# A change to a kernel

A Trainium2 kernel in Tile. Each change is traced through the code before it is run; then its result is given, and at the end why.

## The inputs

The reference program's inputs, by name, type and shape:

~~~text
x: float32 [16, 512, 512]
ctx_768: float32 [16, 120, 384]
g_xattn: float32 [1]
g_ffn: float32 [1]
L0_xattn_Wq: float32 [512, 512]
L0_xattn_bq: float32 [512]
L0_xattn_Wk: float32 [384, 512]
L0_xattn_bk: float32 [512]
L0_xattn_Wv: float32 [384, 512]
L0_xattn_bv: float32 [512]
L0_xattn_Wo: float32 [512, 512]
L0_xattn_bo: float32 [512]
L0_ffn_weight_q: int8 [512, 512]
L0_ffn_weight_scale: float32 [512]
L0_ffn_bias: float32 [512]
~~~

## The kernel

This version passes the check below. Lines that stand in the diff are not repeated here, as marked.

~~~python
from contextlib import ExitStack
import concourse.bass as bass
import concourse.tile as tile
from concourse import mybir, bass_isa
from concourse.masks import make_identity
from concourse._compat import with_exitstack
FP = mybir.dt.float32
HP = mybir.dt.float16
I8 = mybir.dt.int8
I32 = mybir.dt.int32
AF = mybir.ActivationFunctionType
ALU = mybir.AluOpType
AX = mybir.AxisListType
PSUM = bass.MemoryType.PSUM
B, S, D, DC, KV = 16, 512, 512, 384, 120
NS = S // 128
NJ = 4
NG = 4
# ... lines 19 to 24 stand in the diff
def flamingo(ctx, tc, x, y, g_x, g_f, Wq, bq, Wk, bk, Wv, bv, Wo, bo, w8, wsc, fb, out):
# ... lines 26 to 36 stand in the diff
    ps_s = ctx.enter_context(tc.tile_pool(name="ps_s", bufs=1, space=PSUM))
    ps_o = ctx.enter_context(tc.tile_pool(name="ps_o", bufs=1, space=PSUM))
    ps_g = ctx.enter_context(tc.tile_pool(name="ps_g", bufs=4, space=PSUM))
    x_v = x.rearrange("b (p s) d -> b p s d", s=NS)
    o_v = out.rearrange("b (p s) d -> b p s d", s=NS)
    xt = {}
    def load_x(b):
        xt[b] = xp.tile([128, NS, D], FP, tag="x", name=f"x{b}")
        sp.dma_start(out=xt[b], in_=x_v[b])
    load_x(0)
    wf_q = [pp.tile([128, 2, D], FP, tag="P", name=f"wfq{i}") for i in range(2)]
    for i in range(2):
        act.dma_start(out=wf_q[i], in_=Wq[256 * i : 256 * i + 256, :].rearrange("(c p) n -> p c n", p=128))
    bias3 = cp.tile([128, 3, NJ], FP)
    for i, v in enumerate((bq, bk, bv)):
        act.dma_start(out=bias3[:, i, :], in_=v.rearrange("(j p) -> p j", p=128))
    gates = cp.tile([128, 2], FP)
    act.dma_start(out=gates[:, 0:1], in_=g_x.partition_broadcast(128))
    act.dma_start(out=gates[:, 1:2], in_=g_f.partition_broadcast(128))
    tg = cp.tile([128, 2], FP)
    act.activation(tg, gates, AF.Tanh)
    mhalf = cp.tile([128, NS], FP)
    pool.memset(mhalf, -0.5)
    magic = cp.tile([128, 1], FP)
    pool.memset(magic, MAGIC)
    ident = cp.tile([128, 128], HP)
    make_identity(nc, ident)
    sel = cp.tile([KV, NG, 32], FP)
    pool.memset(sel, 0.0)
# ... lines 66 to 76 stand in the diff
    part = cp.tile([128, 8], FP)
    def amax(dst, src, ax):
        dve.tensor_reduce(dst, src, ax, ALU.max, apply_absolute_value=True)
    for i in range(2):
        amax(part[:, i : i + 1], wf_q[i], AX.XY)
    dve.tensor_tensor(stat[:, 0:1], part[:, 0:1], part[:, 1:2], ALU.max)
    amax(stat[:, 1:2], bias3[:, 0, :], AX.X)
    pool.partition_all_reduce(sall[:, 0:2], stat[:, 0:2], 128, bass_isa.ReduceOp.max)
    def pow2(dst, src):
        dve.tensor_scalar(dst, src, 1e-12, None, ALU.max)
        dve.tensor_single_scalar(dst.bitcast(I32), dst.bitcast(I32), EXPMASK, ALU.bitwise_and)
    tq = cp.tile([128, 1], FP)
    dve.scalar_tensor_tensor(tq, sall[:, 1:2], 1.0 / 512, sall[:, 0:1], ALU.mult, ALU.add)
    p_q = cp.tile([128, 1], FP)
    pow2(p_q, tq)
    s_q = cp.tile([128, 1], FP)
    dve.reciprocal(s_q, p_q)
    dve.tensor_scalar(s_q, s_q, 8.0, None, ALU.mult)
    bq4 = cp.tile([128, NJ], FP)
    dve.tensor_scalar(bq4, bias3[:, 0, :], s_q, 4.0, ALU.mult, ALU.mult)
    w_q = cp.tile([128, 2, CQ, D], HP)
    w_k = cp.tile([128, 2, CK, D], HP)
    w_v = cp.tile([128, 2, CK, D], HP)
    w_o = cp.tile([128, 2, CQ, D], HP)
    def split(wt, c0, n, src, s):
        act.activation(wt[:, 0, c0 : c0 + n, :], src, AF.Copy, scale=s)
        dve.scalar_tensor_tensor(
            wt[:, 1, c0 : c0 + n, :], src, s, wt[:, 0, c0 : c0 + n, :], ALU.mult, ALU.subtract
        )
    for i in range(2):
        split(w_q, 2 * i, 2, wf_q[i], s_q)
    y_f = y.rearrange("b k d -> (b k d)").rearrange("(p f) -> p f", p=128)
    NYF = B * KV * DC // 128
    yp = cp.tile([128, 6], FP)
    for i in range(6):
        yt = qsp.tile([128, NYF // 6], FP, tag="qs", name=f"ys{i}")
        sp.dma_start(out=yt, in_=y_f[:, i * (NYF // 6) : (i + 1) * (NYF // 6)])
        amax(yp[:, i : i + 1], yt, AX.X)
    amax(stat[:, 7:8], yp, AX.X)
    def load_k(w, nm):
        ts = [pp.tile([128, 2, D], FP, tag="P", name=f"wf{nm}{i}") for i in range(2)]
        act.dma_start(out=ts[0], in_=w[0:256, :].rearrange("(c p) n -> p c n", p=128))
        act.dma_start(out=ts[1][:, 0:1, :], in_=w[256:384, :].rearrange("(c p) n -> p c n", p=128))
        return ts
    wf_k = load_k(Wk, "k")
    wf_v = load_k(Wv, "v")
    for i, ts in ((2, wf_k), (4, wf_v)):
        amax(part[:, i : i + 1], ts[0], AX.XY)
        amax(part[:, i + 1 : i + 2], ts[1][:, 0, :], AX.X)
        dve.tensor_tensor(stat[:, i : i + 1], part[:, i : i + 1], part[:, i + 1 : i + 2], ALU.max)
    amax(stat[:, 3:4], bias3[:, 1, :], AX.X)
    amax(stat[:, 5:6], bias3[:, 2, :], AX.X)
    wf_o = [hp.tile([128, 2, D], FP, tag=t, name=f"wfo{i}") for i, t in enumerate(("oh", "ol"))]
    for j in range(NJ):
        for i in range(2):
            act.dma_start(
                out=wf_o[i][32 * j : 32 * j + 32],
                in_=Wo[128 * j + 64 * i : 128 * j + 64 * i + 64, :].rearrange("(g d) n -> d g n", d=32),
            )
    for i in range(2):
        amax(part[:, i : i + 1], wf_o[i], AX.XY)
    dve.tensor_tensor(stat[:, 6:7], part[:, 0:1], part[:, 1:2], ALU.max)
    pool.partition_all_reduce(sall[:, 2:8], stat[:, 2:8], 128, bass_isa.ReduceOp.max)
    pv = cp.tile([128, 6], FP)
    dve.tensor_scalar(pv[:, 0:1], sall[:, 2:3], 1e-12, None, ALU.max)
    dve.tensor_scalar(pv[:, 1:2], sall[:, 4:5], 1e-12, None, ALU.max)
    dve.tensor_scalar(pv[:, 2:4], sall[:, 6:8], 1e-12, None, ALU.max)
    ay = cp.tile([128, 1], FP)
    dve.tensor_scalar(ay, sall[:, 7:8], float(DC), None, ALU.mult)
    dve.scalar_tensor_tensor(pv[:, 4:5], sall[:, 2:3], ay, sall[:, 3:4], ALU.mult, ALU.add)
    dve.scalar_tensor_tensor(pv[:, 5:6], sall[:, 4:5], ay, sall[:, 5:6], ALU.mult, ALU.add)
    pow2(pv, pv)
    iv = cp.tile([128, 6], FP)
    dve.reciprocal(iv, pv)
    s8 = cp.tile([128, 4], FP)
    dve.tensor_scalar(s8, iv[:, 0:4], 8.0, None, ALU.mult)
    s_y = s8[:, 3:4]
    py64 = cp.tile([128, 1], FP)
    dve.tensor_scalar(py64, pv[:, 3:4], 1.0 / 64, None, ALU.mult)
    s_k = cp.tile([128, 1], FP)
    dve.tensor_scalar(s_k, iv[:, 4:5], 2.0 ** 9, None, ALU.mult)
    c_k = cp.tile([128, 1], FP)
    dve.scalar_tensor_tensor(c_k, pv[:, 0:1], py64, s_k, ALU.mult, ALU.mult)
    c_v = cp.tile([128, 1], FP)
    dve.tensor_tensor(c_v, pv[:, 1:2], py64, ALU.mult)
    bks = cp.tile([128, NJ], FP)
    dve.tensor_scalar(bks, bias3[:, 1, :], s_k, None, ALU.mult)
    s_o = cp.tile([128, 1], FP)
    dve.tensor_scalar(s_o, iv[:, 5:6], 2.0 ** 13, None, ALU.mult)
    c_o = cp.tile([128, 1], FP)
    dve.scalar_tensor_tensor(c_o, pv[:, 5:6], 2.0 ** -16, pv[:, 2:3], ALU.mult, ALU.mult)
    dve.tensor_tensor(c_o, c_o, tg[:, 0:1], ALU.mult)
    e_s = cp.tile([128, 1], FP)
    dve.scalar_tensor_tensor(e_s, pv[:, 4:5], (32.0 ** -0.5) / (32.0 * 512.0), p_q, ALU.mult, ALU.mult)
    split(w_k, 0, 2, wf_k[0], s8[:, 0:1])
    split(w_k, 2, 1, wf_k[1][:, 0:1, :], s8[:, 0:1])
    split(w_v, 0, 2, wf_v[0], s8[:, 1:2])
    split(w_v, 2, 1, wf_v[1][:, 0:1, :], s8[:, 1:2])
    for i in range(2):
        split(w_o, 2 * i, 2, wf_o[i], s8[:, 2:3])
    bvb = cp.tile([KV, D], FP)
    act.dma_start(out=bvb, in_=bv.partition_broadcast(KV))
    bob = cp.tile([128, D], FP)
    act.dma_start(out=bob, in_=bo.partition_broadcast(128))
    wsg = cp.tile([128, D], FP)
    act.dma_start(out=wsg, in_=wsc.partition_broadcast(128))
    fbb = cp.tile([128, D], FP)
    act.dma_start(out=fbb, in_=fb.partition_broadcast(128))
    dve.tensor_scalar(bob, bob, tg[:, 0:1], None, ALU.mult)
    dve.tensor_scalar(wsg, wsg, tg[:, 1:2], None, ALU.mult)
    dve.tensor_scalar(fbb, fbb, tg[:, 1:2], None, ALU.mult)
    w8t = pp.tile([128, CQ * D // 4], I32, tag="P", name="w8t")
    act.dma_start(out=w8t.rearrange("p (c n) -> p c n", c=CQ), in_=w8.rearrange("(c p) n -> p c n", p=128))
    w8h = pp.tile([128, CQ * D], HP, tag="P", name="w8h")
    pool.tensor_copy(w8h, w8t.bitcast(I8))
# ... lines 192 to 268 stand in the diff
                for c in range(CK):
                    for (wi, yi) in ((0, 0), (0, 1), (1, 0)):
                        pe.matmul(
                            pk[:, j, :], w_k[:, wi, c, 128 * j : 128 * j + 128], yT[:, yi, c, 0:KV],
# ... lines 273 to 295 stand in the diff
                    pe.matmul(
# ... lines 297 to 515 stand in the diff
    "L0_ffn_weight_scale", "L0_ffn_bias",
]
def build(nc, args):
    with tile.TileContext(nc) as tc, tc.manual_schedule():
        flamingo(tc, *args)
def kernel(**inputs):
    import numpy as _np
    import concourse.bacc as _bacc
    from concourse.bass_utils import run_bass_kernel_spmd as _run
    nc = _bacc.Bacc("TRN2", target_bir_lowering=False, num_devices=1)
    arrays, args = {}, []
    for name in _INS:
        a = _np.ascontiguousarray(inputs[name])
        if a.dtype.itemsize == 1:
            a = a.view(_np.int32)
        arrays[f"in_{name}_dram"] = a
        args.append(
            nc.dram_tensor(f"in_{name}_dram", a.shape, mybir.dt.from_np(a.dtype), kind="ExternalInput").ap()
        )
    args.append(nc.dram_tensor("out_0_dram", (B, S, D), FP, kind="ExternalOutput").ap())
    build(nc, args)
    r = _run(nc, [arrays], core_ids=[0])
    return r.results[0]["out_0_dram"]
~~~

## The check

Each version is built for the chip and then run in the instruction-level simulator with its race detector on. The run must end, and the outputs must be finite and agree with the reference within bounds. A version can fail by a data race, a semaphore race, a deadlock, NaN or inf, wrong values, a read of memory that it has not written, or a refusal by the build. The simulator fills memory that was never written with NaN and refuses most reads of bytes that still belong to an earlier tile. Tile gives a tile its slot at its first write; tiles of one tag take their slots in the order in which the code first writes them, while other ready work may be reordered; a deadlock over slots is found when the kernel is built.

## Change 1, to the kernel above

~~~diff
--- before.py
+++ after.py
@@ -19,6 +19,10 @@
 CQ = D // 128
 CK = DC // 128
 MAGIC = 12582912.0
+PERIOD = 44.0
+XBUFS = 5
+QSBUFS = 4
+XQ_SHARED = False
 MSH = 2.0 ** -15
 EXPMASK = 0x7F800000
 @with_exitstack
@@ -26,11 +30,11 @@
     nc = tc.nc
     act, dve, pool, pe, sp = nc.scalar, nc.vector, nc.gpsimd, nc.tensor, nc.sync
     cp = ctx.enter_context(tc.tile_pool(name="const", bufs=1))
-    xp = ctx.enter_context(tc.tile_pool(name="xp", bufs=4))
+    xp = ctx.enter_context(tc.tile_pool(name="xp", bufs=XBUFS))
     fp = ctx.enter_context(tc.tile_pool(name="fp", bufs=2))
     ffp = ctx.enter_context(tc.tile_pool(name="ffp", bufs=4))
     hp = ctx.enter_context(tc.tile_pool(name="hp", bufs=1))
-    qsp = ctx.enter_context(tc.tile_pool(name="qsp", bufs=6))
+    qsp = ctx.enter_context(tc.tile_pool(name="qsp", bufs=QSBUFS))
     pp = ctx.enter_context(tc.tile_pool(name="pp", bufs=4))
     op = ctx.enter_context(tc.tile_pool(name="op", bufs=4))
     sm = ctx.enter_context(tc.tile_pool(name="sm", bufs=3))
@@ -66,11 +70,11 @@
     for g in range(NG):
         pool.memset(sel[:, g].rearrange("p (a b) -> p a b", b=NG)[:, :, g : g + 1], 1.0)
     ks = [cp.tile([97, NG, NJ, KV], HP, name=f"ks{i}") for i in range(2)]
-    kd = [cp.tile([128, NJ, NG, KV], HP, name=f"kd{i}") for i in range(2)]
+    kd = cp.tile([128, NJ, NG, KV], HP)
+    pool.memset(kd, 0.0)
     yhl = cp.tile([128, 2, DC], HP)
     for i in range(2):
         pool.memset(ks[i][96:97], -(2.0 ** 15))
-        pool.memset(kd[i], 0.0)
     pool.memset(yhl, 0.0)
     stat = cp.tile([128, 8], FP)
     sall = cp.tile([128, 8], FP)
@@ -192,77 +196,85 @@
     w_f = cp.tile([128, CQ * CQ, 128], HP)
     sp.dma_start_transpose(w_f, w8h)
     w_fv = w_f.rearrange("p (o i) n -> p i o n", i=CQ)
+    plan = []
+    def at(t, f, *args):
+        plan.append((t, len(plan), f, args))
     def rstd_of(mv, tagp):
-        ve = sm.tile([128, NS], FP, tag=tagp + "ve")
+        ve = sm.tile([128, NS], FP, tag=tagp + "ve", name="ve")
         pool.tensor_scalar(ve, mv[:, :, 1], 1e-5, None, ALU.add)
-        r0 = sm.tile([128, NS], FP, tag=tagp + "r0")
+        r0 = sm.tile([128, NS], FP, tag=tagp + "r0", name="r0")
         pool.tensor_tensor(r0, ve, mhalf, ALU.pow)
-        t = sm.tile([128, NS], FP, tag=tagp + "t")
+        t = sm.tile([128, NS], FP, tag=tagp + "t", name="t")
         pool.tensor_tensor(t, r0, r0, ALU.mult)
         pool.tensor_tensor(t, t, ve, ALU.mult)
         pool.tensor_scalar(t, t, -0.5, 1.5, ALU.mult, ALU.add)
         return r0, t
-    xT = {}
-    def stage_A(b):
-        st = sm.tile([128, NS, 6], FP, tag="st1", name="st1")
-        mv = sm.tile([128, NS, 2], FP, tag="mv1", name="mv1")
-        r4 = sm.tile([128, NS], FP, tag="r4", name="r4")
+    xT, V, QS, qhl, OT = {}, {}, {}, {}, {}
+    def plan_A(b, T):
         box = {}
-        items = []
         def stats(s):
-            def f():
-                dve.bn_stats(st[:, s, :], xt[b][:, s, :])
-                dve.bn_aggr(mv[:, s, :], st[:, s, :])
-            return f
-        def scal():
-            for k in ("xh", "xl"):
-                box[k] = hp.tile([128, NS, D], HP, tag=k, name=k)
-            r0, t = rstd_of(mv, "a")
-            dve.scalar_tensor_tensor(r4, r0, 4.0, t, ALU.mult, ALU.mult)
+            if s == 0:
+                box["st"] = sm.tile([128, NS, 6], FP, tag="st1", name="st1")
+                box["mv"] = sm.tile([128, NS, 2], FP, tag="mv1", name="mv1")
+            dve.bn_stats(box["st"][:, s, :], xt[b][:, s, :])
+            dve.bn_aggr(box["mv"][:, s, :], box["st"][:, s, :])
+        def scal1():
+            box["rt"] = rstd_of(box["mv"], "a")
+        def scal2():
+            box["r4"] = sm.tile([128, NS], FP, tag="r4", name="r4")
+            dve.scalar_tensor_tensor(box["r4"], box["rt"][0], 4.0, box["rt"][1], ALU.mult, ALU.mult)
         def norm(s):
-            def f():
-                xf = ffp.tile([128, D], FP, tag="f", name="xf")
-                dve.tensor_scalar(
-                    xf, xt[b][:, s, :], mv[:, s, 0:1], r4[:, s : s + 1], ALU.subtract, ALU.mult
-                )
-                xh, xl = box["xh"], box["xl"]
-                act.activation(xh[:, s, :], xf, AF.Copy)
-                pool.tensor_tensor(xl[:, s, :], xf, xh[:, s, :], ALU.subtract)
-                pool.tensor_tensor(xt[b][:, s, :], xt[b][:, s, :], bob, ALU.add)
-            return f
+            box["xf", s] = ffp.tile([128, D], FP, tag="f", name="xf")
+            dve.tensor_scalar(
+                box["xf", s], xt[b][:, s, :], box["mv"][:, s, 0:1], box["r4"][:, s : s + 1],
+                ALU.subtract, ALU.mult,
+            )
+        def high(s):
+            if s == 0:
+                box["xh"] = hp.tile([128, NS, D], HP, tag="xh", name="xh")
+            act.activation(box["xh"][:, s, :], box["xf", s], AF.Copy)
+        def low(s):
+            if s == 0:
+                box["xl"] = hp.tile([128, NS, D], HP, tag="xl", name="xl")
+            pool.tensor_tensor(box["xl"][:, s, :], box["xf", s], box["xh"][:, s, :], ALU.subtract)
+        def addb(s):
+            pool.tensor_tensor(xt[b][:, s, :], xt[b][:, s, :], bob, ALU.add)
+        def tr(i):
+            t = hp.tile([128, NS * CQ, 128], HP, tag=f"xT{i}", name=f"xT{i}")
+            sp.dma_start_transpose(t, box[("xh", "xl")[i]].rearrange("p s d -> p (s d)"))
+            xT[b, i] = t.rearrange("d (s c) p -> d c s p", c=CQ)
+        if b:
+            at(T - 66, load_x, b)
+        for s in range(NS):
+            at(T - 60 + s, stats, s)
+        at(T - 55.9, scal1)
+        at(T - 54.5, scal2)
+        for s in range(NS):
+            at(T - 54 + 2.5 * s, norm, s)
+            at(T - 53.4 + 2.5 * s, high, s)
+            at(T - 52.7 + 2.5 * s, low, s)
+            at(T - 22 + 3 * s, addb, s)
+        at(T - 44.5, tr, 0)
+        at(T - 43.5, tr, 1)
+    def plan_K(b, T):
+        i = b % 2
+        box = {}
+        def ld():
+            box["y"] = hp.tile([KV, DC], FP, tag="y", name="yt")
+            sp.dma_start(out=box["y"], in_=y[b])
+        def yhigh():
+            act.activation(yhl[0:KV, 0, :], box["y"], AF.Copy, scale=s_y[0:KV])
+        def ylow():
+            dve.scalar_tensor_tensor(
+                yhl[0:KV, 1, :], box["y"], s_y[0:KV], yhl[0:KV, 0, :], ALU.mult, ALU.subtract
+            )
         def tr():
-            t = [hp.tile([128, NS * CQ, 128], HP, tag=f"xT{i}", name=f"xT{i}") for i in range(2)]
-            sp.dma_start_transpose(t[0], box["xh"].rearrange("p s d -> p (s d)"))
-            sp.dma_start_transpose(t[1], box["xl"].rearrange("p s d -> p (s d)"))
-            xT[b] = [v.rearrange("d (s c) p -> d c s p", c=CQ) for v in t]
-        for s in range(NS):
-            items.append((b - 1.55 + 0.05 * s, stats(s)))
-        items.append((b - 1.36, scal))
-        for s in range(NS):
-            items.append((b - 1.34 + 0.08 * s, norm(s)))
-        items.append((b - 1.0, tr))
-        return items
-    V = {}
-    kst = {}
-    def stage_K(b):
-        i = b % 2
-        def ld():
-            yt = hp.tile([KV, DC], FP, tag="y", name="yt")
-            sp.dma_start(out=yt, in_=y[b])
-            kst["y", b] = yt
-        def sp_():
-            yt = kst["y", b]
-            act.activation(yhl[0:KV, 0, :], yt, AF.Copy, scale=s_y[0:KV])
-            dve.scalar_tensor_tensor(
-                yhl[0:KV, 1, :], yt, s_y[0:KV], yhl[0:KV, 0, :], ALU.mult, ALU.subtract
-            )
-            yT = hp.tile([128, 2, CK, 128], HP, tag="yT", name="yT")
+            box["yT"] = hp.tile([128, 2, CK, 128], HP, tag="yT", name="yT")
             sp.dma_start_transpose(
-                yT.rearrange("d h c p -> d (h c) p"), yhl.rearrange("p h d -> p (h d)")
-            )
-            kst["yT", b] = yT
+                box["yT"].rearrange("d h c p -> d (h c) p"), yhl.rearrange("p h d -> p (h d)")
+            )
         def kproj():
-            yT = kst["yT", b]
+            yT = box["yT"]
             pk = ps_g.tile([128, NJ, KV], FP, tag="g", name="pk")
             for j in range(NJ):
                 n = 0
@@ -273,23 +285,30 @@
                             start=n == 0, stop=n == 3 * CK - 1,
                         )
                         n += 1
-            kf = hp.tile([128, NJ, KV], FP, tag="kf", name="kf")
+            box["pk"] = pk
+        def kfull():
+            box["kf"] = hp.tile([128, NJ, KV], FP, tag="kf", name="kf")
             dve.scalar_tensor_tensor(
-                kf, pk, c_k, bks.unsqueeze(2).to_broadcast([128, NJ, KV]), ALU.mult, ALU.add
-            )
-            kh = hp.tile([128, NJ, KV], HP, tag="kh", name="kh")
-            act.activation(kh, kf, AF.Copy)
-            kl = hp.tile([128, NJ, KV], HP, tag="kl", name="kl")
-            pool.tensor_tensor(kl, kf, kh, ALU.subtract)
-            for g in range(NG):
-                r = slice(32 * g, 32 * g + 32)
-                sp.dma_start(out=kd[i][r, :, g, :], in_=kh[r])
-                sp.dma_start(out=ks[i][0:32, g], in_=kh[r])
-                sp.dma_start(out=ks[i][32:64, g], in_=kh[r])
-                sp.dma_start(out=ks[i][64:96, g], in_=kl[r])
+                box["kf"], box["pk"], c_k, bks.unsqueeze(2).to_broadcast([128, NJ, KV]),
+                ALU.mult, ALU.add,
+            )
+        def khigh():
+            box["kh"] = hp.tile([128, NJ, KV], HP, tag="kh", name="kh")
+            act.activation(box["kh"], box["kf"], AF.Copy)
+        def klow():
+            box["kl"] = hp.tile([128, NJ, KV], HP, tag="kl", name="kl")
+            pool.tensor_tensor(box["kl"], box["kf"], box["kh"], ALU.subtract)
+        def dkd(g):
+            r = slice(32 * g, 32 * g + 32)
+            sp.dma_start(out=kd[r, :, g, :], in_=box["kh"][r])
+        def dks(g):
+            r = slice(32 * g, 32 * g + 32)
+            sp.dma_start(out=ks[i][0:32, g], in_=box["kh"][r])
+            sp.dma_start(out=ks[i][32:64, g], in_=box["kh"][r])
+            sp.dma_start(out=ks[i][64:96, g], in_=box["kl"][r])
         def vproj():
-            yT = kst["yT", b]
-            pvv = ps_g.tile([KV, D], FP, tag="g", name="pvv")
+            yT = box["yT"]
+            box["pv"] = pvv = ps_g.tile([KV, D], FP, tag="g", name="pvv")
             n = 0
             for c in range(CK):
                 for (yi, wi) in ((0, 0), (0, 1), (1, 0)):
@@ -297,219 +316,231 @@
                         pvv, yT[:, yi, c, 0:KV], w_v[:, wi, c, :], start=n == 0, stop=n == 3 * CK - 1
                     )
                     n += 1
+        def vfull():
             V[b] = fp.tile([KV, D], FP, tag="V", name="V")
-            dve.scalar_tensor_tensor(V[b], pvv, c_v[0:KV], bvb, ALU.mult, ALU.add)
-        return [(b - 2.0, ld), (b - 1.5, sp_), (b - 1.05, kproj), (b - 0.3, vproj)]
-    QS = {}
-    qhl = {}
-    def stage_Q(b):
-        items = []
-        qh = fp.tile([128, NJ, S], HP, tag="qh", name="qh")
-        ql = hp.tile([128, NJ, S], HP, tag="xl", name="ql")
-        qhl[b] = qh
+            dve.scalar_tensor_tensor(V[b], box["pv"], c_v[0:KV], bvb, ALU.mult, ALU.add)
+        at(T - 72, ld)
+        at(T - 58, yhigh)
+        at(T - 57, ylow)
+        at(T - 56, tr)
+        at(T - 52, kproj)
+        at(T - 49.8, kfull)
+        at(T - 49, khigh)
+        at(T - 48.4, klow)
+        for g in range(NG):
+            at(T - 48.3 + 0.7 * g, dkd, g)
+            at(T - 42 + 2 * g, dks, g)
+        at(T - 14, vproj)
+        at(T - 11.5, vfull)
+    def plan_Q(b, T):
+        box = {}
         def proj(j):
-            def f():
-                pq = ps_g.tile([128, S], FP, tag="g", name="pq")
-                n = 0
-                for c in range(CQ):
-                    for (wi, xi) in ((0, 0), (0, 1), (1, 0)):
-                        pe.matmul(
-                            pq.rearrange("p (s t) -> p s t", t=128),
-                            w_q[:, wi, c, 128 * j : 128 * j + 128], xT[b][xi][:, c],
-                            start=n == 0, stop=n == 3 * CQ - 1,
-                        )
-                        n += 1
-                act.activation(qh[:, j, :], pq, AF.Identity, bias=bq4[:, j : j + 1])
-                dve.scalar_tensor_tensor(
-                    ql[:, j, :], pq, bq4[:, j : j + 1], qh[:, j, :], ALU.add, ALU.subtract
-                )
-            return f
-        def stack():
-            for g in range(NG):
-                t = qsp.tile([97, NJ, S], HP, tag="qs", name=f"qs{b}_{g}")
-                QS[b, g] = t
-                r = slice(32 * g, 32 * g + 32)
-                sp.dma_start(out=t[0:32], in_=qh[r])
-                sp.dma_start(out=t[32:64], in_=ql[r])
-                sp.dma_start(out=t[64:96], in_=qh[r])
+            box["p", j] = pq = ps_g.tile([128, S], FP, tag="g", name="pq")
+            n = 0
+            for c in range(CQ):
+                for (wi, xi) in ((0, 0), (0, 1), (1, 0)):
+                    pe.matmul(
+                        pq.rearrange("p (s t) -> p s t", t=128),
+                        w_q[:, wi, c, 128 * j : 128 * j + 128], xT[b, xi][:, c],
+                        start=n == 0, stop=n == 3 * CQ - 1,
+                    )
+                    n += 1
+        def high(j):
+            if j == 0:
+                qhl[b] = fp.tile([128, NJ, S], HP, tag="qh", name="qh")
+            act.activation(qhl[b][:, j, :], box["p", j], AF.Identity, bias=bq4[:, j : j + 1])
+        def low(j):
+            if j == 0:
+                box["ql"] = hp.tile([128, NJ, S], HP, tag="xl", name="ql")
+            dve.scalar_tensor_tensor(
+                box["ql"][:, j, :], box["p", j], bq4[:, j : j + 1], qhl[b][:, j, :],
+                ALU.add, ALU.subtract,
+            )
+        def stack(g):
+            t = qsp.tile([97, NJ, S], HP, tag="qs", name=f"qs{b}_{g}")
+            QS[b, g] = t
+            r = slice(32 * g, 32 * g + 32)
+            sp.dma_start(out=t[0:32], in_=qhl[b][r])
+            sp.dma_start(out=t[32:64], in_=box["ql"][r])
+            sp.dma_start(out=t[64:96], in_=qhl[b][r])
+        def mx(j, s):
+            box["m", j, s] = pm = ps_g.tile([128, NG, KV], FP, tag="g", name="pm")
+            pe.matmul(pm, qhl[b][:, j, 128 * s : 128 * s + 128], kd[:, j], start=True, stop=True)
+        def red(j, s):
+            if j == 0 and s == 0:
+                box["M"] = sm.tile([128, NS, NG, NJ], FP, tag="M", name="M")
+            dve.tensor_reduce(box["M"][:, s, :, j], box["m", j, s], AX.X, ALU.max)
+        def mh():
+            box["Mh"] = sm.tile([128, NS, NG * NJ], HP, tag="Mh", name="Mh")
+            dve.tensor_scalar(box["Mh"], box["M"].rearrange("p s g j -> p s (g j)"), MSH, None, ALU.mult)
+        def mt():
+            box["pmt"] = pmt = ps_g.tile([16, S], FP, tag="g", name="pmt")
+            for s in range(NS):
+                pe.matmul(pmt[:, 128 * s : 128 * s + 128], box["Mh"][:, s, :], ident, start=True, stop=True)
+        def me():
+            box["mT"] = hp.tile([16, S], HP, tag="mT", name="mT")
+            act.activation(box["mT"], box["pmt"], AF.Copy)
+        def row(g):
+            sp.dma_start(out=QS[b, g][96:97], in_=box["mT"][4 * g : 4 * g + 4, :])
         for j in range(NJ):
-            items.append((b - 0.9 + 0.14 * j, proj(j)))
-        items.append((b - 0.45, stack))
-        return items
-    def stage_C(b):
+            t = T - 40 + 6.5 * j
+            at(t, proj, j)
+            at(t + 2.8, high, j)
+            at(t + 3.5, low, j)
+            for s in range(NS):
+                at(t + 4 + 1.4 * s, mx, j, s)
+                at(t + 4.4 + 1.4 * s, red, j, s)
+        for g in range(NG):
+            at(T - 16.3 + 2 * g, stack, g)
+            at(T - 8.3 + 0.7 * g, row, g)
+        at(T - 11.4, mh)
+        at(T - 11.0, mt)
+        at(T - 10.5, me)
+    def plan_D(b, T):
         i = b % 2
-        items = []
-        M = sm.tile([128, NS, NG, NJ], FP, tag="M", name="M")
-        def mx(j, s):
-            def f():
-                pm = ps_g.tile([128, NG, KV], FP, tag="g", name="pm")
-                pe.matmul(
-                    pm, qhl[b][:, j, 128 * s : 128 * s + 128], kd[i][:, j], start=True, stop=True
-                )
-                dve.tensor_reduce(M[:, s, :, j], pm, AX.X, ALU.max)
-            return f
-        def row():
-            Mh = sm.tile([128, NS, NG * NJ], HP, tag="Mh", name="Mh")
-            dve.tensor_scalar(Mh, M.rearrange("p s g j -> p s (g j)"), MSH, None, ALU.mult)
-            pmt = ps_g.tile([16, S], FP, tag="g", name="pmt")
-            for s in range(NS):
-                pe.matmul(pmt[:, 128 * s : 128 * s + 128], Mh[:, s, :], ident, start=True, stop=True)
-            mT = hp.tile([16, S], HP, tag="mT", name="mT")
-            act.activation(mT, pmt, AF.Copy)
-            for g in range(NG):
-                sp.dma_start(out=QS[b, g][96:97], in_=mT[4 * g : 4 * g + 4, :])
-        for j in range(NJ):
-            for s in range(NS):
-                items.append((b - 0.7 + 0.14 * j + 0.03 * s, mx(j, s)))
-        items.append((b - 0.1, row))
-        return items
-    den = {}
-    Ou = {}
-    OT = {}
-    def stage_D(b):
-        i = b % 2
-        items = []
+        box = {}
         P = {}
         def sc(g, h):
-            def f():
-                pss = ps_s.tile([KV, 2, S], FP, tag="s", name="pss")
-                for k in range(2):
-                    j = 2 * h + k
-                    pe.matmul(pss[:, k, :], ks[i][:, g, j, :], QS[b, g][:, j, :], start=True, stop=True)
-                P[g, h] = pp.tile([KV, 2, S], FP, tag="P", name="P")
-                act.activation(P[g, h], pss, AF.Exp, scale=e_s[0:KV])
-            return f
+            box["s", g, h] = pss = ps_s.tile([KV, 2, S], FP, tag="s", name="pss")
+            for k in range(2):
+                j = 2 * h + k
+                pe.matmul(pss[:, k, :], ks[i][:, g, j, :], QS[b, g][:, j, :], start=True, stop=True)
+        def ex(g, h):
+            P[g, h] = pp.tile([KV, 2, S], FP, tag="P", name="P")
+            act.activation(P[g, h], box["s", g, h], AF.Exp, scale=e_s[0:KV])
         def av(g):
-            def f():
-                if g == 0:
-                    den[b] = ps_o.tile([128, S], FP, tag="den", name="den")
-                po = ps_o.tile([128, S], FP, tag="o", name="po")
-                for j in range(NJ):
-                    r = slice(32 * j, 32 * j + 32)
-                    pe.matmul(po[r], V[b][:, 128 * j + 32 * g : 128 * j + 32 * g + 32],
-                              P[g, j // 2][:, j % 2, :], start=True, stop=True,
-                              tile_position=(0, 32 * j))
-                for j in range(NJ):
-                    r = slice(32 * j, 32 * j + 32)
-                    pe.matmul(den[b][r], sel[:, g, :], P[g, j // 2][:, j % 2, :],
-                              start=g == 0, stop=g == NG - 1, tile_position=(0, 32 * j))
-                Ou[b, g] = op.tile([128, S], FP, tag="ou", name="ou")
-                act.activation(Ou[b, g], po, AF.Copy, scale=s_o)
-            return f
+            if g == 0:
+                box["den"] = ps_o.tile([128, S], FP, tag="den", name="den")
+            box["o"] = po = ps_o.tile([128, S], FP, tag="o", name="po")
+            for j in range(NJ):
+                r = slice(32 * j, 32 * j + 32)
+                pe.matmul(po[r], V[b][:, 128 * j + 32 * g : 128 * j + 32 * g + 32],
+                          P[g, j // 2][:, j % 2, :], start=True, stop=True, tile_position=(0, 32 * j))
+            for j in range(NJ):
+                r = slice(32 * j, 32 * j + 32)
+                pe.matmul(box["den"][r], sel[:, g, :], P[g, j // 2][:, j % 2, :],
+                          start=g == 0, stop=g == NG - 1, tile_position=(0, 32 * j))
+        def ev(g):
+            box["u", g] = op.tile([128, S], FP, tag="ou", name="ou")
+            act.activation(box["u", g], box["o"], AF.Copy, scale=s_o)
         def rec():
-            rc = hp.tile([128, S], FP, tag="rc", name="rc")
-            dve.reciprocal(rc, den[b])
-            Ou[b, "rc"] = rc
-            OT[b] = [hp.tile([128, NG, S], HP, tag=t, name=t) for t in ("oh", "ol")]
-        def fin(g):
-            def f():
-                R = ffp.tile([128, D], FP, tag="f", name="R")
-                dve.stream_shuffle(R, Ou[b, "rc"], [g] * 32)
-                o = Ou[b, g]
-                pool.tensor_tensor(o, o, R, ALU.mult)
-                act.activation(OT[b][0][:, g, :], o, AF.Copy)
-                pool.tensor_tensor(OT[b][1][:, g, :], o, OT[b][0][:, g, :], ALU.subtract)
-            return f
+            box["rc"] = hp.tile([128, S], FP, tag="rc", name="rc")
+            dve.reciprocal(box["rc"], box["den"])
+        def shuf(g):
+            box["R", g] = ffp.tile([128, D], FP, tag="f", name="R")
+            dve.stream_shuffle(box["R", g], box["rc"], [g] * 32)
+        def mul(g):
+            pool.tensor_tensor(box["u", g], box["u", g], box["R", g], ALU.mult)
+        def high(g):
+            if g == 0:
+                OT[b, 0] = hp.tile([128, NG, S], HP, tag="oh", name="oh")
+            act.activation(OT[b, 0][:, g, :], box["u", g], AF.Copy)
+        def low(g):
+            if g == 0:
+                OT[b, 1] = hp.tile([128, NG, S], HP, tag="ol", name="ol")
+            pool.tensor_tensor(OT[b, 1][:, g, :], box["u", g], OT[b, 0][:, g, :], ALU.subtract)
         for g in range(NG):
             for h in range(2):
-                items.append((b + 0.24 * g + 0.12 * h, sc(g, h)))
-            items.append((b + 0.24 * g + 0.25, av(g)))
-        items.append((b + 1.0, rec))
-        for g in range(NG):
-            items.append((b + 1.02 + 0.04 * g, fin(g)))
-        return items
-    def stage_W(b):
-        items = []
-        st = sm.tile([128, NS, 6], FP, tag="st2", name="st2")
-        mv = sm.tile([128, NS, 2], FP, tag="mv2", name="mv2")
-        am = sm.tile([128, NS], FP, tag="am", name="am")
-        nm = sm.tile([128, NS], FP, tag="nm", name="nm")
-        xs = sm.tile([128, NS], FP, tag="xs", name="xs")
-        qs = sm.tile([128, NS], FP, tag="qsc", name="qsc")
-        xc = hp.tile([128, NS, D], FP, tag="xc", name="xc")
+                t = T + 5.5 * (2 * g + h)
+                at(t, sc, g, h)
+                at(t + 0.6, ex, g, h)
+            at(T + 5.5 * (2 * g + 1) + 2.6, av, g)
+            at(T + 5.5 * (2 * g + 1) + 4.7, ev, g)
+            at(T + 46.8 + 2.0 * g, shuf, g)
+            at(T + 47.5 + 2.5 * g, mul, g)
+            at(T + 48.9 + 2.5 * g, high, g)
+            at(T + 50.1 + 2.5 * g, low, g)
+        at(T + 43.3, rec)
+    def plan_W(b, T):
         box = {}
         def wo(s):
-            def f():
-                pw = ps_g.tile([128, D], FP, tag="g", name="pw")
-                n = 0
-                for g in range(NG):
-                    for (oi, wi) in ((0, 0), (0, 1), (1, 0)):
-                        pe.matmul(pw, OT[b][oi][:, g, 128 * s : 128 * s + 128], w_o[:, wi, g, :],
-                                  start=n == 0, stop=n == 3 * NG - 1)
-                        n += 1
-                x1 = xt[b][:, s, :]
-                dve.scalar_tensor_tensor(x1, pw, c_o, x1, ALU.mult, ALU.add)
-                dve.bn_stats(st[:, s, :], x1)
-                dve.bn_aggr(mv[:, s, :], st[:, s, :])
-                pool.tensor_scalar(nm[:, s : s + 1], mv[:, s, 0:1], -1.0, None, ALU.mult)
-                act.activation(xc[:, s, :], x1, AF.Identity, bias=nm[:, s : s + 1])
-                amax(am[:, s : s + 1], xc[:, s, :], AX.X)
-                pool.tensor_tensor(x1, x1, fbb, ALU.add)
-            return f
-        def scal():
-            box["q"] = hp.tile([128, NS, D], HP, tag="xT0", name="xq")
-            r0, t = rstd_of(mv, "w")
-            r = sm.tile([128, NS], FP, tag="r2", name="r2")
-            pool.tensor_tensor(r, r0, t, ALU.mult)
+            box["w", s] = pw = ps_g.tile([128, D], FP, tag="g", name="pw")
+            n = 0
+            for g in range(NG):
+                for (oi, wi) in ((0, 0), (0, 1), (1, 0)):
+                    pe.matmul(pw, OT[b, oi][:, g, 128 * s : 128 * s + 128], w_o[:, wi, g, :],
+                              start=n == 0, stop=n == 3 * NG - 1)
+                    n += 1
+        def res(s):
+            x1 = xt[b][:, s, :]
+            dve.scalar_tensor_tensor(x1, box["w", s], c_o, x1, ALU.mult, ALU.add)
+            if s == 0:
+                for k, n in (("st", 6), ("mv", 2)):
+                    box[k] = sm.tile([128, NS, n], FP, tag=k + "2", name=k)
+                for k in ("am", "nm"):
+                    box[k] = sm.tile([128, NS], FP, tag=k, name=k)
+            dve.bn_stats(box["st"][:, s, :], x1)
+            dve.bn_aggr(box["mv"][:, s, :], box["st"][:, s, :])
+        def neg(s):
+            pool.tensor_scalar(box["nm"][:, s : s + 1], box["mv"][:, s, 0:1], -1.0, None, ALU.mult)
+        def cen(s):
+            if s == 0:
+                box["xc"] = hp.tile([128, NS, D], FP, tag="xc", name="xc")
+            act.activation(box["xc"][:, s, :], xt[b][:, s, :], AF.Identity, bias=box["nm"][:, s : s + 1])
+        def mxa(s):
+            amax(box["am"][:, s : s + 1], box["xc"][:, s, :], AX.X)
+        def addb(s):
+            pool.tensor_tensor(xt[b][:, s, :], xt[b][:, s, :], fbb, ALU.add)
+        def scal1():
+            r0, t = rstd_of(box["mv"], "w")
+            box["r"] = sm.tile([128, NS], FP, tag="r2", name="r2")
+            pool.tensor_tensor(box["r"], r0, t, ALU.mult)
+        def scal2():
             a = sm.tile([128, NS], FP, tag="a2", name="a2")
-            pool.tensor_tensor(a, am, r, ALU.mult)
+            dve.tensor_tensor(a, box["am"], box["r"], ALU.mult)
             dve.tensor_scalar(a, a, 1e-6, None, ALU.max)
-            pool.tensor_scalar(xs, a, 1.0 / 127.0, None, ALU.mult)
+            box["xs"] = sm.tile([128, NS], FP, tag="xs", name="xs")
+            pool.tensor_scalar(box["xs"], a, 1.0 / 127.0, None, ALU.mult)
             ra = sm.tile([128, NS], FP, tag="ra", name="ra")
             dve.reciprocal(ra, a)
-            dve.scalar_tensor_tensor(qs, ra, 127.0, r, ALU.mult, ALU.mult)
+            box["qs"] = sm.tile([128, NS], FP, tag="qsc", name="qsc")
+            dve.scalar_tensor_tensor(box["qs"], ra, 127.0, box["r"], ALU.mult, ALU.mult)
         def quant(s):
-            def f():
-                act.activation(xc[:, s, :], xc[:, s, :], AF.Identity, bias=magic, scale=qs[:, s : s + 1])
-                dve.tensor_scalar(box["q"][:, s, :], xc[:, s, :], MAGIC, None, ALU.subtract)
-            return f
+            xc = box["xc"]
+            act.activation(xc[:, s, :], xc[:, s, :], AF.Identity, bias=magic, scale=box["qs"][:, s : s + 1])
+        def integ(s):
+            if s == 0:
+                box["q"] = hp.tile([128, NS, D], HP, tag="xT0" if XQ_SHARED else "xq", name="xq")
+            dve.tensor_scalar(box["q"][:, s, :], box["xc"][:, s, :], MAGIC, None, ALU.subtract)
         def tr():
             box["T"] = hp.tile([128, NS * CQ, 128], HP, tag="xqT", name="xqT")
             sp.dma_start_transpose(box["T"], box["q"].rearrange("p s d -> p (s d)"))
         def ffn(s):
-            def f():
-                pf = ps_g.tile([128, D], FP, tag="g", name="pf")
-                for c in range(CQ):
-                    pe.matmul(pf.rearrange("p (o n) -> p o n", n=128), box["T"][:, s * CQ + c, :],
-                              w_fv[:, c], start=c == 0, stop=c == CQ - 1)
-                t = ffp.tile([128, D], FP, tag="f", name="t")
-                dve.scalar_tensor_tensor(t, pf, xs[:, s : s + 1], wsg, ALU.mult, ALU.mult)
-                pool.tensor_tensor(xt[b][:, s, :], xt[b][:, s, :], t, ALU.add)
-            return f
+            box["f", s] = pf = ps_g.tile([128, D], FP, tag="g", name="pf")
+            for c in range(CQ):
+                pe.matmul(pf.rearrange("p (o n) -> p o n", n=128), box["T"][:, s * CQ + c, :],
+                          w_fv[:, c], start=c == 0, stop=c == CQ - 1)
+        def deq(s):
+            box["t", s] = ffp.tile([128, D], FP, tag="f", name="t")
+            dve.scalar_tensor_tensor(
+                box["t", s], box["f", s], box["xs"][:, s : s + 1], wsg, ALU.mult, ALU.mult
+            )
+        def fin(s):
+            pool.tensor_tensor(xt[b][:, s, :], xt[b][:, s, :], box["t", s], ALU.add)
         def store():
             sp.dma_start(out=o_v[b], in_=xt[b])
         for s in range(NS):
-            items.append((b + 1.22 + 0.1 * s, wo(s)))
-        items.append((b + 1.61, scal))
-        for s in range(NS):
-            items.append((b + 1.63 + 0.05 * s, quant(s)))
-        items.append((b + 1.85, tr))
-        for s in range(NS):
-            items.append((b + 1.98 + 0.08 * s, ffn(s)))
-        items.append((b + 2.3, store))
-        return items
-    todo = []
+            t = T + 60 + 6.2 * s
+            at(t, wo, s)
+            at(t + 2.7, res, s)
+            at(t + 4.1, neg, s)
+            at(t + 4.3, cen, s)
+            at(t + 5.0, mxa, s)
+            at(T + 87 + 1.3 * s, addb, s)
+            at(T + 86.7 + 0.9 * s, quant, s)
+            at(T + 87.5 + 0.9 * s, integ, s)
+            at(T + 95.5 + 4 * s, ffn, s)
+            at(T + 96.6 + 4 * s, deq, s)
+            at(T + 97.4 + 4 * s, fin, s)
+        at(T + 83.2, scal1)
+        at(T + 85.8, scal2)
+        at(T + 91, tr)
+        at(T + 111, store)
     for b in range(B):
-        if b:
-            todo.append((b - 1.69, lambda b=b: load_x(b)))
-        todo += [(b - 1.56, "A", b), (b - 2.01, "K", b), (b - 0.91, "Q", b), (b - 0.71, "C", b),
-                 (b - 0.001, "D", b), (b + 1.21, "W", b)]
-    import heapq
-    stages = {"A": stage_A, "K": stage_K, "Q": stage_Q, "C": stage_C, "D": stage_D, "W": stage_W}
-    h = []
-    n = 0
-    for it in todo:
-        h.append((round(it[0], 5), n, it[1:]))
-        n += 1
-    heapq.heapify(h)
-    while h:
-        _, _, it = heapq.heappop(h)
-        if callable(it[0]):
-            it[0]()
-        else:
-            for k, f in stages[it[0]](it[1]):
-                heapq.heappush(h, (round(k, 5), n, (f,)))
-                n += 1
+        for p in (plan_A, plan_K, plan_Q, plan_D, plan_W):
+            p(b, PERIOD * b)
+    for _, _, f, args in sorted(plan, key=lambda p: p[:2]):
+        f(*args)
 _INS = [
     "x", "ctx_768", "g_xattn", "g_ffn", "L0_xattn_Wq", "L0_xattn_bq", "L0_xattn_Wk", "L0_xattn_bk",
     "L0_xattn_Wv", "L0_xattn_bv", "L0_xattn_Wo", "L0_xattn_bo", "L0_ffn_weight_q",
~~~

### Trace

1. The diff, hunk by hunk.
- Hunk 1 adds the constants `PERIOD = 44.0`, `XBUFS = 5`, `QSBUFS = 4` and `XQ_SHARED = False`.
- Hunk 2 takes `xp` from 4 to 5 buffers and `qsp` from 6 to 4.
- Hunk 3 makes `kd` one const tile instead of two; its memset moves with it.
- - Hunk 4 replaces the stage lists with `at(t, f, ...)`. `plan_A` covers tags x, f, xh, xl, xT0 and xT1. `plan_K` covers y, yT, kf, kh, kl, V and `ks`/`kd`.
- Hunk 5 holds the `pk` evacuation and the `kd`/`ks` DMAs, split per g.
- Hunk 6 holds `vfull`, `plan_Q` (qh, ql under tag xl, qs, PSUM tag g), `plan_D` (P, ou, den, o, s, rc, oh, ol), `plan_W` (xc, new tag xq, xqT) and the sorted emission.

2. SBUF, bytes per partition.
- Const: small tiles 832 (24 at 32, `bias3` 64), `ident` 256, `sel` 512, `ks` 7680, `kd` 3840, `yhl` 1536, the four weight tiles 28672, four row tiles 8192, `w_f` 4096. Sum 55616.
- xp 40960, fp 12288, ffp 8192, qsp 16384, pp 16384, op 8192.
- hp: xh, xl, xT0, xT1, oh, ol, xq and xqT at 4096 each make 32768; y 1536, yT 1536, kf 1920, kh 960, kl 960, mT 1024, rc 2048 and xc 8192 bring it to 50944.
- sm: 1088 × 3 = 3264.
- Total 212224. The Trainium skill's SBUF page gives 224 KiB less a 16 KiB scratch, about 212800, so about 600 bytes remain. The former total is 211968: +8192 (x), −8192 (qs), −3840 (kd), +4096 (xq) is +256. It fits, narrowly. PSUM is unchanged: 2 + 2 + 4 = 8 banks.

3. Can one `kd` be overwritten while in use? `dkd` of batch b stands at T−48.3 to T−46.2. `mx(j, s)` reads at T−40+6.5j+4+1.4s, so from T−36 to T−12.3. The next batch's `dkd(0)` is at T+44−48.3 = T−4.3, after the last read in code order, so the write-after-read is tracked. Only the blocks `kd[r, :, g, :]` are ever written, and the memset zeros elsewhere stay. `ks[i]` is written at T−42 to T−36, read until T+38.5 and rewritten at T+46.

4. Does a reader come before its writer in the sorted list?
- A: load −66, stats −60 to −57, `scal1` −55.9, `scal2` −54.5, `norm` −54 to −46.5, `high` to −45.9, `low` to −45.2, `tr` −44.5 and −43.5; `proj` starts at −40.
- K: ld −72, `yhigh` −58, `ylow` −57, `tr` −56, `kproj` −52, `kfull` −49.8, `khigh` −49, `klow` −48.4, `dkd` −48.3.
- Q: the last `red` is at −11.9, `mh` −11.4, `mt` −11, `me` −10.5, `row` from −8.3; the last `stack` is −10.3, after `low(3)` at −17.
- D: `ex(g,1)` at 11g+6.1, `av(g)` 11g+8.1, `ev` 11g+10.2; `rec` 43.3 follows `av(3)` at 41.1; `shuf(3)` 52.8 comes before `mul(3)` 55.0; `low(3)` 57.6.
- W: `wo` 60, `res(3)` 81.3, `scal1` 83.2, `mxa(3)` 83.6, `scal2` 85.8, `quant(0)` 86.7, `integ(3)` 90.2, `tr` 91, `ffn` 95.5, `fin(3)` 109.4, `store` 111. `addb` starts at 87, after `cen(3)` at 82.9.
Every box key is set before it is read, including those set under `s == 0`.

5. Single-buffer tags: is each tile first written after the old one's last reader?
- xl holds `xl` (read at −43.5), then `ql` from −36.5 (read until −10.3), then the next `xl` at −8.7.
- xT0: read to −20.5, rewritten at −0.5. yT: `vproj` reads at −14, the next write is −12.
- - oh/ol: read to 78.6, rewritten at 92.9. xc: last use 90.2, next 108.3. rc: 52.8 against 87.3. xq, xqT, kf, kh, kl and mT have wider gaps than xc.
All hold.

6. Rotating tags.
- x: store of b at T+111, load of b+5 at T+154. Four slots would have put a load at T+110, so five are what the plan needs.
- P: `ex(2,0)` at 22.6 needs `av(0)` at 8.1. ou: the next `ev(0)` at 54.2 follows `low(0)` at 50.1. V and qh, two each, are clear.
- f: in phase modulo 44 the order is R0 2.8, R1 4.8, R2 6.8, t0 8.6, R3 8.8. R3 takes R0's slot, freed by `mul(0)` at 3.5.
- PSUM tag g: proj lives 3.5 units, pw 2.7, pv 2.5, pk 2.2, pf 1.1, pm 0.4. At phase 17.3 proj, pw and pm are live, three of four; phases 12.2, 16.0, 23.8 and 30.3 also show three.

7. Tag qs with four slots: is `stack(g)` of b behind the last reader of `QS[b-1, g]`? That reader is `sc(g,1)` at T−44+5.5(2g+1): −38.5, −27.5, −16.5, −5.5. The stacks are at −16.3, −14.3, −12.3, −10.3. For g = 3 the stack is emitted 4.8 before the read that frees its slot. With six slots this did not arise. Is that a cycle?

8. Following it: SP stops at `stack(3)` of b until `sc(3,1)` of b−1 is done on PE. That matmul needs `ps_s`, freed by `ex(3,0)` at −10.4 on ACT, plus older `ks` and `QS` data. ACT just before has `me` (−10.5), whose mT slot was freed by rows of the previous batch.
PE work between is `wo(3)` of b−2 (−9.4) and `kproj` of b+1 (−8). `kproj` needs yT of b+1, whose transpose is emitted on SP at −12, ahead of `stack(3)`; its PSUM slot comes from a `pm` already reduced by DVE. Nothing PE or ACT needs before `sc(3,1)` sits on SP behind `stack(3)`: `row` (−8.3) and `dkd` (−4.3) serve later work. So SP stalls and is released; no loop closes on the engines. A slot is given at first write and other ready work may go on, so `sc(3,1)` can be placed while the stack waits. Only a builder that places instructions strictly in code order would refuse; the printed lines do not show what `manual_schedule()` does there.

9. In the prologue, six `ys` tiles now share four slots; each `amax(yp[:, i : i + 1], yt, AX.X)` is written before the next DMA, so slots come back in order.

10. Operand rules. `scal2` moves one product to `dve.tensor_tensor` on SBUF tiles. Pool operations touch only SBUF tiles; PSUM is read by DVE and ACT alone. PSUM writers remain the matmuls, with the same start flags. All transposes stay on the SP queue.

11. Weighing. No reader precedes its writer, and all slot orders but one close in code order. The riskiest access is `stack(3)` into the slot of `QS[b-1, 3]`; it closes through `sc(3,1)` on PE, which waits for nothing behind it on SP. The second risk is the SBUF margin of about 600 bytes. The forecast is a pass, with a build-time slot deadlock as the main alternative.

Verdict before the run: it passes the check (chance of passing: 69 in 100).

### Result

The version passed the check.

## Why change 1 passed

A near version deadlocked:

~~~text
DeadlockException: Deadlock detected!
Tile xT0_1453 (needed by I-1454, InstDmaTransposeAnt from kernel.py::244) is waiting for a slot of tag 'xT0' (without tag= or offset=, a tile's tag is its name) of pool 'hp' (bufs=1); all of that tag's slots are held by xq_1451.
If the tiles on a line above must be live at the same time, raise bufs= for their tag or give some of them another tag.
  line 567, in kernel: build(nc, args)
  line 550, in build: with tile.TileContext(nc) as tc, tc.manual_schedule():
~~~

From that version to this one:

~~~diff
--- before.py
+++ after.py
@@ -22,6 +22,6 @@
 PERIOD = 44.0
 XBUFS = 5
-QSBUFS = 5
-XQ_SHARED = True
+QSBUFS = 4
+XQ_SHARED = False
 MSH = 2.0 ** -15
 EXPMASK = 0x7F800000
~~~

The nearest break is the slot of tag `xT0`. `at(T + 87.5 + 0.9 * s, integ, s)` for batch b and `at(T - 44.5, tr, 0)` for batch b+3 both fall at T+87.5, exact in floating point, and `sorted(plan, key=lambda p: p[:2])` puts batch b first.

With `XQ_SHARED = True`, `integ(0)` therefore gives `xq` the only `xT0` slot. Next on SP comes the `xT0` transpose. The slot is freed only after batch b's transpose of `box["q"]` at T+91, which is later on the same SP queue. That fits the message: `xT0_1453` waits for tag `xT0` in pool `hp` (bufs=1), held by `xq_1451`. The message names the tiles; the SP order comes from the code.

`XQ_SHARED = False` gives `xq` its own tag, used from T+87.5 to T+91 and next written at T+131.5. `xT0` then passes from its last `proj` at T−20.5 to the next transpose at T−0.5.

The extra 4096 bytes are paid by `QSBUFS = 4`: five would total 216320 against the about 208 KiB of the SBUF page. Four slots make `stack(3)` wait for `sc(3,1)`, which needs nothing behind it on SP.

On a chip. No chip run of this version is shown, and a pass in the simulator leaves that open.

The trace in hindsight. The forecast was right. Steps 5, 7 and 8 decided it. Step 5 lets `xq` pass among the "wider gaps" (T+91 to T+131.5) without naming the T+87.5 collision that the separate tag removes, so the line that made the near version fail stayed unweighed.

The recount holds throughout: 212224 bytes, three live tiles of PSUM tag g at the five phases listed, and `stack(3)` at −10.3 against `sc(3,1)` at −5.5. 

Step 8 rested on unseen behaviour of `manual_schedule()`. The pass settles that a stack waiting on SP for a later PE read is accepted, and that the margin of about 600 bytes fits.

To carry over. When a hand-timed plan lets two tiles share a one-slot tag, compare the holder's last reader with the other tile's first writer in sorted order, ties included. If both are transposes on one queue whose order `tc.manual_schedule()` fixes and the writer comes first, the build deadlocks.
